# A change to a kernel

A Trainium2 kernel in raw Bass. Each change is traced through the code before it is run; then its result is given, and at the end why.

## The inputs

From the reference program:

~~~python
kernel_name = 'mk_decoder_preln_d1_seqx_r8_5a46d4'
~~~

The reference program's inputs, by name, type and shape:

~~~text
x: float32 [32, 128, 128]
ctx_1024: float32 [32, 128, 128]
L0_attn_W_attn: float32 [384, 128]
L0_attn_b_attn: float32 [384]
L0_attn_W_proj: float32 [128, 128]
L0_attn_b_proj: float32 [128]
L0_xattn_Wk: float32 [128, 128]
L0_xattn_Wv: float32 [128, 128]
L0_xattn_bv: float32 [128]
L0_xattn_Wq: float32 [128, 128]
L0_xattn_bq: float32 [128]
L0_xattn_Wo: float32 [128, 128]
L0_xattn_bo: float32 [128]
L0_ffn_router_w: float32 [8, 128]
L0_ffn_w_gate: float32 [8, 128, 256]
L0_ffn_w_up: float32 [8, 128, 256]
L0_ffn_w_down: float32 [8, 256, 128]
L0_ffn_sw_gate: float32 [128, 256]
L0_ffn_sw_up: float32 [128, 256]
L0_ffn_sw_down: float32 [256, 128]
L0_ffn_gate_w: float32 [1, 128]
~~~

## The kernel

This version passes the check below. Parts that the changes do not touch are left out, as marked.

~~~python
from contextlib import ExitStack
import concourse.bass as bass
from concourse import mybir
fp32 = mybir.dt.float32
fp32r = mybir.dt.float32r
bf16 = mybir.dt.bfloat16
u32 = mybir.dt.uint32
ALU = mybir.AluOpType
ACT = mybir.ActivationFunctionType
AX = mybir.AxisListType
B = 32
T = 128
C = 128
# ... lines 14 to 16 left out
NG = B // GB
HJ = 4
# ... lines 19 to 21 left out
VW = 32
E = 8
FF = 256
NE = E + 1
FT = FF // 128
EPS = 1e-5
QSCALE = HD ** -0.5
XSCALE = C ** -0.5
MASKED = -3.0e38
HIDDEN = -1.0e30
REG = B * T + T
TILES = 2 * B + E - 1
SPARE = E - 1
XROWS = E * REG + SPARE * T
TRASH = 2 * B * T
RW = 132
RK = 33
AHEAD = 3
XL = 16
GATES_AFTER = 2
# ... lines 42 to 47 stand in the diff
        ("turn_x2", 18, None, None),
        ("turn_max", 25, None, None),
# ... lines 50 to 60 stand in the diff
        ("scores", -4, None, None),
        ("xout", -10, None, None),
        ("turn_ffn", -11, None, None),
        ("xscores", -9, None, None),
        ("turn_x2", -8, None, None),
        ("turn_y", -7, None, None),
        ("values", -6, None, None),
        ("scores_t", -5, None, None),
        ("project_v", -2, None, None),
        ("router", -11, None, None),
        ("attn_out", -7, None, None),
        ("gate_up", -42, None, None),
        ("tall_sums", -6, None, None),
        ("turn_xprobs", -9, None, None),
        ("ranks", -15, None, 0),
        ("turn_x", 0, None, 0),
# ... lines 77 to 127 left out
LATE = {"weights": NJ, "split": 2, "gate_up": 1}
# ... lines 129 to 152 left out
        bank = BANK[name][item[2]] if name == "project" else BANK[name]
# ... lines 154 to 163 left out
def build(nc, x, ctx_in, W_attn, b_attn, W_proj, b_proj, Wk, Wv, bv, Wq, bq, Wo, bo, router_w,
          w_gate, w_up, w_down, sw_gate, sw_up, sw_down, gate_w, rope, lo_sign, out):
    ctx = ExitStack()
    with ctx:
        def sb(name, shape, dt=fp32):
            return ctx.enter_context(nc.sbuf_tensor(name, shape, dt))
        def sem(name):
            return ctx.enter_context(nc.semaphore(name))
# ... lines 172 to 175 left out
        qk = sb("qk", [128, 2, 2, GB * T])
# ... lines 177 to 179 left out
        wide = sb("wide", [128, 2 * E * 2 * FF], fp32r)
        k_heads = wide[:, 0:2 * HJ * GB * T].bitcast(fp32).rearrange("p (g i t) -> p g i t", g=2, i=HJ)
        q_heads = wide[:, 2 * HJ * GB * T:].bitcast(fp32).rearrange("p (g i t) -> p g i t", g=2, i=HJ)
        wgu_hi = wide[:, 0:E * 2 * FF].rearrange("p (e f) -> p e f", e=E)
        wgu_lo = wide[:, E * 2 * FF:].rearrange("p (e f) -> p e f", e=E)
# ... lines 185 to 198 left out
        ctx_t = sb("ctx_t", [T, 4, C])
# ... lines 200 to 225 left out
        wgs_hi = sb("wgs_hi", [128, 2 * FF], fp32r)
        wgs_lo = sb("wgs_lo", [128, 2 * FF], fp32r)
# ... lines 228 to 235 left out
        ident = sb("ident", [128, 128])
# ... lines 237 to 256 left out
        wd = sb("wd", [128, NE, FT, C])
        flat = probs[:].rearrange("p r h t -> p (r h t)")
        raw = flat[:, 0:12 * C].rearrange("p (k c) -> p k c", c=C)
        wa = raw[:, 0:3, :]
        wsq = raw[:, 3:8, :]
        bcol = raw[:, 8:10, :]
        h_all = flat[:, 0:2 * FT * 512].rearrange("p (r f t) -> p r f t", r=2, f=FT)
        silu = flat[:, 2 * FT * 512:3 * FT * 512].rearrange("p (f t) -> p f t", f=FT)
        kcol = sb("kcol", [T, 1])
        ids = sb("ids", [T, 1], u32)
        ramps = sb("ramps", [T, 32], u32)
        wgs_raw = flat[:, 3072:3072 + 2 * FF]
        ramp32 = sb("ramp32", [T, 32])
        ypair = x3T[:].rearrange("p (b c) -> p b c", b=B)
        wgu_raw = [m[:, 0:4 * 2 * FF].rearrange("p (e f) -> p e f", e=4) for m in (vst[:].rearrange("p u h v -> p (u h v)"), flat)]
        xload = sb("xload", [T, XL, RW])
        xload_i = xload[:].bitcast(u32)
        padrow = sb("padrow", [T, E + SPARE, RW])
        padrow_i = padrow[:].bitcast(u32)
        xe_hi = xe[:, 0]
# ... lines 277 to 292 stand in the diff
        out_written = sem("out_written")
        filled = [sem(f"bank_filled{i}") for i in range(len(SLOT))]
        drained = [sem(f"bank_drained{i}") for i in range(len(SLOT))]
        set_filled = [sem(f"set_filled{i}") for i in range(4)]; set_drained = [sem(f"set_drained{i}") for i in range(4)]
        const_ready = sem("const_ready"); arranged = sem("arranged"); pool_step = sem("pool_step"); setup_done = sem("setup_done")
        dve_step = sem("dve_step"); heads_cleared = sem("heads_cleared"); ones_set = sem("ones_set"); act_step = sem("act_step")
        x_stats = sem("x_stats"); x_rstd = sem("x_rstd"); x_centred = sem("x_centred"); x_normed = sem("x_normed")
        x_part = sem("x_part"); x_ln = sem("x_ln");
        xbias_added = sem("xbias_added")
        k_placed = [sem("k_placed0"), sem("k_placed1")]; q_placed = [sem("q_placed0"), sem("q_placed1")]
        scored = sem("scored"); maxed = sem("maxed"); copied = sem("copied"); scored_t = sem("scored_t")
        max_placed = sem("max_placed"); exped = sem("exped")
        y_inverse = sem("y_inverse")
        x1_part = sem("x1_part"); x1_stats = sem("x1_stats"); x1_ln = sem("x1_ln"); x1_rstd = sem("x1_rstd")
        x1b_ready = sem("x1b_ready"); xn2_ready = sem("xn2_ready"); xneg_ready = sem("xneg_ready")
        x_inverse = sem("x_inverse")
        x2_part = sem("x2_part"); x2_stats = sem("x2_stats"); x2_ln = sem("x2_ln"); x2_rstd = sem("x2_rstd");
        xn3_ready = sem("xn3_ready");
        topped = sem("topped"); centred = sem("centred"); route_exped = sem("route_exped")
        ranked = sem("ranked"); routed = sem("routed"); scattered = [[sem(f"scattered{p}{u}") for u in range(GB)] for p in range(2)]
        rows_copied = sem("rows_copied"); pool_const = sem("pool_const"); padded = sem("padded"); pad_in = sem("pad_in")
        tables = sem("tables"); table_ready = sem("table_ready"); pad_ready = sem("pad_ready")
        tabled = sem("tabled"); route_step = sem("route_step"); consts_cast = sem("consts_cast"); wgs_in = sem("wgs_in")
        wgs_split = sem("wgs_split"); wgu_hi_done = sem("wgu_hi_done"); wgu_split = sem("wgu_split")
        xb_split = sem("xb_split"); xb_hi_done = sem("xb_hi_done")
        gate_done = sem("gate_done"); up_done = sem("up_done"); silu_done = sem("silu_done"); h_ready = sem("h_ready")
        down_done = sem("down_done"); mixed = sem("mixed")
        xloaded = [sem(f"xloaded{i}") for i in range(XL)]
# ... lines 321 to 327 stand in the diff
            def __init__(self, engine):
                self.engine = engine
                self.passed = {}
            def ge(self, s, n):
                if n > self.passed.get(s, 0):
                    self.engine.wait_ge(s, n)
                    self.passed[s] = n
            def bank_free(self, item):
                slot, n = FILL[item]
                bank, first, width = SLOT[slot]
                if n == 0:
                    self.ge(set_drained[bank], 1)
                self.ge(drained[slot], n)
                return PM[bank][:, first:first + width]
            def bank_filled(self, item):
                slot, n = FILL[item]
                bank, first, width = SLOT[slot]
                self.ge(filled[slot], n + 1)
                return PM[bank][:, first:first + width], drained[slot]
# ... lines 347 to 351 left out
            def scores_free(self, item):
# ... lines 353 to 362 left out
                return [SC[score_bank(item, j)] for j in range(NJ)]
# ... lines 364 to 369 left out
        def _(sp):
            w = Waits(sp)
            sp.dma_start(res[:, 0:GB, :], x[0:GB].rearrange("b t c -> t b c")).then_inc(x_in[0], 16)
            sp.dma_start(wa, W_attn.rearrange("(k p) c -> p k c", p=128)).then_inc(w_in, 16)
            sp.dma_start(cols[:, 0:1], b_attn[2 * C:3 * C].rearrange("(p a) -> p a", a=1)).then_inc(w_in, 16)
            sp.dma_start(cols[:, 1:2], bv.rearrange("(p a) -> p a", a=1)).then_inc(w_in, 16)
            sp.dma_start(cols[:, 2:3], bq.rearrange("(p a) -> p a", a=1)).then_inc(w_in, 16)
            sp.dma_start(rows[:, 0, :], b_proj.rearrange("(a n) -> a n", a=1)).then_inc(w_in, 16)
            sp.dma_start(rows[:, 1, :], bo.rearrange("(a n) -> a n", a=1)).then_inc(w_in, 16)
            sp.dma_start(rows[:, 2:4, :], b_attn[0:2 * C].rearrange("(a k n) -> a k n", a=1, k=2)).then_inc(w_in, 16)
            sp.dma_start(rope4[:], rope[0:HD // 2]).then_inc(w_in, 16)
            sp.dma_start(res[:, GB:B, :], x[GB:B].rearrange("b t c -> t b c")).then_inc(x_in[1], 16)
            for u in range(4):
                sp.dma_start(ctx_t[:, u, :], ctx_in[u]).then_inc(ctx_loaded[u], 16)
            for e in range(NE):
                sp.dma_start(wd[:, e, :, :], (w_down[e] if e < E else sw_down).rearrange("(k p) c -> p k c", p=128))\
                    .then_inc(wd_in, 16)
            for k, m in enumerate((sw_gate, sw_up)):
                sp.dma_start(wgs_raw[:, k * FF:(k + 1) * FF], m).then_inc(wgs_in, 16)
            def turn_x2(b):
# ... lines 390 to 392 left out
                sp.dma_start(ctx_t[:, b % 4, :], ctx_in[b + 4])\
                    .then_inc(ctx_loaded[b % 4], 16)
            def project(g, n):
                w.bank_read(("project", g, n))
                if g < 2:
                    sp.wait_ge(heads_cleared, 2 * g + n + 1)
                w.ge(scored_t, NJ * GB * (g - 1))
                heads, placed = ((k_heads, k_placed), (q_heads, q_placed))[n]
                for i in range(HJ):
                    sp.dma_start(heads[i:128:HJ, g % 2, i, :], qk[i:128:HJ, g % 2, 1 - n, :]).then_inc(placed[g % 2], 16)
            def turn_max(b):
                w.bank_read(("turn_max", b))
                w.ge(scored_t, NJ * (b - 1))
                sp.dma_start(max_row[0:128:32, b % 2, :].rearrange("p (i t) -> p i t", i=HJ).bitcast(fp32),
# ... lines 407 to 409 left out
            for e in range(E):
                for k, m in enumerate((w_gate[e], w_up[e])):
                    sp.dma_start(wgu_raw[e // 4][:, e % 4, k * FF:(k + 1) * FF], m).then_inc(wgu_in[e // 4], 16)
            sp.wait_ge(pad_ready, 2)
            for j in range(SPARE):
                sp.dma_start(xs[E * REG + j * T:E * REG + (j + 1) * T, :], padrow[:, E + j, :]).then_inc(pad_in, 16)
            sp.wait_ge(pad_in, 16 * SPARE)
            sp.wait_ge(tables, 1)
            for e in range(E):
                row = sp.value_load(padpos[0:1, e:e + 1], min_val=0, max_val=XROWS - T)
                sp.dma_start(xs[bass.ds(row, T), :], padrow[:, e, :]).then_inc(padded, 16)
            for u in range(GB):
                sp.wait_ge(scattered[0][u], 16 * 2 * NG // 2)
                sp.wait_ge(scattered[1][u], 16 * 2 * NG // 2)
            sp.wait_ge(padded, 16 * E)
# ... lines 425 to 435 stand in the diff
                    .then_inc(y_loaded[g], 16)
            for g in range(NG):
                sp.wait_ge(y_both, g + 1)
                sp.dma_start(out[g * GB:(g + 1) * GB].rearrange("b t c -> t b c"), res[:, g * GB:(g + 1) * GB, :])\
                    .then_inc(out_written, 16)
            sp.wait_ge(out_written, 16 * NG)
        @block.gpsimd
        def _(pool):
            w = Waits(pool)
            steps = [0]
            def step(ins):
                steps[0] += 1
                ins.then_inc(pool_step, 1)
                pool.wait_ge(pool_step, steps[0])
            def norm_x_rows(g):
# ... lines 451 to 453 left out
                pool.tensor_tensor(xn1[:], part, mv1[:, :, 0:1].broadcast_to([T, GB, C]), ALU.subtract).then_inc(x_centred, 1)
                w.ge(x_centred, g + 1)
                pool.tensor_tensor(xn1[:], xn1[:], rs1[:].rearrange("p (u a) -> p u a", a=1).broadcast_to([T, GB, C]), ALU.mult)\
# ... lines 457 to 466 left out
            diagonal(ident)
# ... lines 468 to 506 left out
            def scatter(b, k):
                g, u = b // GB, b % GB
                w.ge(routed, g + 1)
                pool.indirect_dma_start(out=xs, out_offset=bass.IndirectOffsetOnAxis(ap=posu[:, g % 2, k, u:u + 1], axis=0),
                                        in_=xrow[:, g % 2, k, u, :], in_offset=None).then_inc(scattered[g % 2][u], 16)
            def attn_out(b):
                w.bank_read(("attn_out", b))
                w.bank_read(("xout", b - 4))
                pool.tensor_tensor(x1b[:, b % 4, :], x1[:, b % 4, :], bias2[:], ALU.add).then_inc(x1b_ready, 1)
            def weights(n):
                if n == 0:
                    pool.memset(padrow[:], 0.0).then_inc(pad_ready, 1)
                    pool.wait_ge(pad_ready, 1)
                    pool.iota(padrow_i[:, :, C + 1], pattern=[[T, E + SPARE]], base=TRASH, channel_multiplier=1).then_inc(pad_ready, 1)
            w.run("POOL", {"norm_x": norm_x,
                   "attn_out": attn_out, "scatter": scatter, "weights": weights})
# ... lines 523 to 529 stand in the diff
                pool.tensor_tensor(ypair[:, g * GB:(g + 1) * GB, :], yload[:, g * GB:(g + 1) * GB, 0:C],
                                   yload[:, g * GB:(g + 1) * GB, C:2 * C], ALU.add).then_inc(y_paired, 1)
        @block.tensor
        def _(pe):
            w = Waits(pe)
            pe.wait_ge(const_ready, FIRST_CONSTS)
            pe.wait_ge(w_in, 16 * W_LOADS)
            for k in range(3):
                pe.transpose(PM[0][:, k * C:(k + 1) * C], wa[:, k, :], ident[:])
            pe.transpose(PM[0][:, 3 * C:4 * C], wsq[:, 0, :], ident[:]).then_inc(set_filled[0], 1)
            pe.transpose(PM[1][:, 0:C], wsq[:, 4, :], ident[:])
            pe.transpose(PM[1][:, C:C + NE], wr[:], ident[0:NE, 0:NE])
            pe.wait_ge(arranged, 2)
            for k in range(2):
                mm = pe.matmul(PM[1][:, 2 * C + k:2 * C + k + 1], brow[:, k, :], one_row[:, 0:1], start=True, stop=True)
            mm.then_inc(set_filled[1], 1)
            pe.matmul(PM[2][:, 0:C], wsq[:, 3, :], wsq[:, 1, :], start=True, stop=True)
            pe.matmul(PM[2][:, C:C + 1], wsq[:, 1, :], cols[:, 2:3], start=True, stop=True)
            pe.matmul(PM[2][:, 2 * C:4 * C], rope_rows[:], rope4[:].rearrange("p k t -> p (k t)"), start=True, stop=True).then_inc(set_filled[2], 1)
# ... lines 549 to 551 left out
            pe.matmul(PM[3][:, 0:C], wsq[:, 2, :], woT[:], start=True, stop=True)
            pe.matmul(PM[3][:, C:2 * C], bcol[:, 0, :], wpT[:], start=True, stop=False)
            pe.matmul(PM[3][:, C:2 * C], one_row[:], rows[:, 0, :], start=False, stop=True)
            pe.matmul(PM[3][:, 2 * C:3 * C], bcol[:, 1, :], woT[:], start=True, stop=False)
            pe.matmul(PM[3][:, 2 * C:3 * C], one_row[:], rows[:, 1, :], start=False, stop=True).then_inc(set_filled[3], 1)
            def turn_x(g):
                bank = w.bank_free(("turn_x", g))
                w.ge(x_normed, g + 1)
                for u in range(GB):
                    mm = pe.transpose(bank[:, u * T:(u + 1) * T], xn1[:, u, :], ident[:])
                mm.then_inc(put_bank(("turn_x", g)), 1)
# ... lines 563 to 575 left out
            def scores(b):
# ... lines 577 to 580 left out
                for j in range(NJ):
                    r = slice(32 * j, 32 * (j + 1))
                    pe.matmul(bank[j][:], qk[r, g % 2, 0, ts], k_heads[r, g % 2, :, ts], start=True, stop=True)
                if b == 0:
                    pe.wait_ge(const_ready, CONSTS)
                for j in range(NJ):
                    r = slice(32 * j, 32 * (j + 1))
                    for a in range(4):
                        keys = T - 32 * a
                        mm = pe.matmul(bank[j][32 * a:32 * (a + 1), :].rearrange("p (i t) -> p i t", i=HJ)[:, :, 32 * a:], ident16[r, r],
                                       causal[r, 0, a, 32 * a:].rearrange("p (i t) -> p i t", i=1).broadcast_to([32, HJ, keys]),
                                       start=False, stop=True, skip_group_check=True)
                    mm.then_inc(scored, 1)
            def turn_max(b):
                bank = w.bank_free(("turn_max", b))
                w.ge(maxed, NJ * (b + 1))
                pe.transpose(bank[0:NH, 0:T], negmax[:, b % 2, :], ident[:]).then_inc(put_bank(("turn_max", b)), 1)
            def scores_t(b):
# ... lines 599 to 606 left out
                for j in range(NJ):
                    r = slice(32 * j, 32 * (j + 1))
                    pe.matmul(bank[j][:], qk[r, g % 2, 1, ts], q_heads[r, g % 2, :, ts], start=False, stop=True)
                for j in range(NJ):
                    r = slice(32 * j, 32 * (j + 1))
                    for a in range(4):
                        last = 32 * (a + 1)
                        mm = pe.matmul(bank[j][32 * a:last, :].rearrange("p (i t) -> p i t", i=HJ)[:, :, 0:last], ident16[r, r],
                                       causal[r, 1, a, 0:last].rearrange("p (i t) -> p i t", i=1).broadcast_to([32, HJ, last]),
                                       start=False, stop=True, skip_group_check=True)
                    mm.then_inc(scored_t, 1)
            def values(b):
# ... lines 619 to 621 left out
                for j in range(NJ):
                    for i in range(HJ):
                        h = j * HJ + i
                        mm = pe.matmul(bank[VW * i:VW * (i + 1), j * T:(j + 1) * T], vst[:, b % 4, h, :],
                                       probs[:, b % 2, h, :], start=True, stop=True, skip_group_check=True)
                mm.then_inc(put_bank(("values", b)), 1)
            def tall_sums(b):
                bank = w.bank_free(("tall_sums", b))
                w.bank_read(("values", b))
                for j in range(NJ):
                    mm = pe.transpose(bank[:, j * T:(j + 1) * T], yu[:, j * T:(j + 1) * T], ident[:])
                mm.then_inc(put_bank(("tall_sums", b)), 1)
            def turn_y(b):
                bank = w.bank_free(("turn_y", b))
                w.bank_read(("tall_sums", b))
                pe.transpose(bank[:, 0:T], yn[:], ident[:]).then_inc(put_bank(("turn_y", b)), 1)
# ... lines 638 to 641 left out
            def turn_x2(b):
# ... lines 643 to 645 left out
                pe.transpose(bank[:, 0:T], xn2[:], ident[:])
                pe.transpose(bank[:, T:2 * T], ctx_t[:, b % 4, :], ident[:])\
# ... lines 648 to 659 left out
            def turn_xprobs(b):
                bank = w.bank_free(("turn_xprobs", b))
                w.bank_read(("xscores", b))
                pe.transpose(bank[:, 0:T], xprobs[:], ident[:]).then_inc(put_bank(("turn_xprobs", b)), 1)
            def xout(b):
                bank = w.bank_free(("xout", b))
                w.bank_read(("turn_xprobs", b))
                pe.matmul(bank[:, 0:C], xprobsT[:], cm[:, b % 2, :], start=True, stop=True)\
                    .then_inc(put_bank(("xout", b)), 1)
            def turn_ffn(b):
                bank = w.bank_free(("turn_ffn", b))
                w.ge(xn3_ready, b + 1)
                pe.transpose(bank[:, 0:T], xrow[:, (b // GB) % 2, 0, b % GB, 0:C], ident[:]).then_inc(put_bank(("turn_ffn", b)), 1)
            def router(b):
                bank = w.bank_free(("router", b))
                w.bank_read(("turn_ffn", b))
                pe.matmul(bank[:, 0:NE], x3T[:, b * T:(b + 1) * T], wrT[:], start=True, stop=True).then_inc(put_bank(("router", b)), 1)
            def ranks(g):
                bank = w.bank_free(("ranks", g))
                w.ge(ranked, g + 1)
                nxt = cum[:, (g + 1) % 2, 0, :]
# ... lines 681 to 698 stand in the diff
                            mm = pe.matmul(dst[:], a[:, col:col + 128], m[:, k, :], start=(r == 0), stop=(r == 2))
                        mm.then_inc(done, 1)
            def down(g):
                pe.wait_ge(h_ready, FT * (g + 1))
                if g == 0:
                    pe.wait_ge(wd_in, 16 * NE)
                    for k in range(len(SLOT)):
                        pe.wait_ge(drained[k], FILLS[k])
                w.ge(mixed, g - 1)
                if g == AHEAD:
                    pe.wait_ge(xe_y, TILES)
                for f in range(FT):
                    for t in range(GB):
                        mm = pe.matmul(PM[g % 2][:, t * C:(t + 1) * C], h_all[:, g % 2, f, t * T:(t + 1) * T],
                                       wd[:, E, f, :], start=(f == 0 and t == 0), stop=(f == FT - 1 and t == GB - 1),
                                       skip_group_check=True)
                mm.then_inc(down_done, 1)
            w.run("PE", dict(turn_x=turn_x, project=project, project_v=project_v, scores=scores, turn_max=turn_max, scores_t=scores_t,
                       values=values, tall_sums=tall_sums, turn_y=turn_y, attn_out=attn_out, turn_x2=turn_x2,
                       xproject=xproject, xscores=xscores, turn_xprobs=turn_xprobs, xout=xout, turn_ffn=turn_ffn,
                       router=router, ranks=ranks, gate_up=gate_up))
            for g in range(1, AHEAD):
                gate_up(g)
                down(g - 1)
            pe.wait_ge(tables, 2)
            for k in range(2):
                mm = pe.matmul(PM[2][0:1, k * 128:(k + 1) * 128], tab[:, 2 + k, 0:1], ident[:], start=True, stop=True)
            mm.then_inc(tabled, 1)
# ... lines 727 to 758 stand in the diff
            expert = {}
            regs = [[pe.alloc_register(f"expert{p}{k}") for k in range(4)] for p in range(QUADS)]
            def load_experts(i):
                quad = regs[i // 4 % QUADS]
                pe.reg_load(quad, tabrow[0:1, 0, i:i + 4])
                for k in range(4):
                    expert[i + k] = pe.snap(quad[k], min_val=0, max_val=E - 1)
            load_experts(0)
            for s in range(TILES + DOWNS_AFTER):
                if s < TILES:
                    turn(s)
                if 0 <= s - GATES_AFTER < TILES:
                    gates(s - GATES_AFTER, expert[s - GATES_AFTER])
                if s % 4 == 3 and s + 1 < TILES:
# ... lines 773 to 784 stand in the diff
            w = Waits(act)
            for n, m in enumerate((W_proj, Wo, Wq, Wk, Wv)):
                act.dma_start(wsq[:, (0, 4, 3, 1, 2)[n], :], m).then_inc(w_in, 16)
            act.dma_start(wr[0:E, :], router_w).then_inc(w_in, 16)
            act.dma_start(wr[E:NE, :], gate_w).then_inc(w_in, 16)
            act.preload_act_table_set("natural_log_exp_and_others")
            def turn_max(b):
                bank, drain = w.bank_filled(("turn_max", b))
                w.ge(max_placed, 16 * b)
                act.activation(max_rows[:], bank[0:NH, 0:T], ACT.Copy).then_inc(drain, 1)
            def rstd_x(g):
                w.ge(x_stats, g + 1)
                if g == 0:
                    act.wait_ge(const_ready, FIRST_CONSTS)
                act.activation(ln1[:], mv1[:, :, 1], ACT.Ln, bias=eps[:, 0:1]).then_inc(x_ln, 1)
                w.ge(x_ln, g + 1)
                act.activation(rs1[:], ln1[:], ACT.Exp, scale=-0.5).then_inc(x_rstd, 1)
            def turn_x(g):
# ... lines 803 to 805 left out
                act.activation(xT[:, g % 2, :], bank[:], ACT.Copy).then_inc(drain, 1)
            def project_v(b):
# ... lines 808 to 810 left out
                act.activation(vst[:, b % 4, :, 0:HD], bank[:, 0:C].rearrange("p (h d) -> p h d", d=HD), ACT.Copy)\
                    .then_inc(drain, 1)
            def copy(b, j):
                w.ge(scored, NJ * b + j + 1)
                w.ge(maxed, NJ * (b - 1) + j + 1)
                act.activation(s_copy[:, j - 2, :], SC[score_bank(("scores", b), j)][:], ACT.Copy).then_inc(copied, 1)
            def exps(b, j):
                w.ge(scored_t, NJ * b + j + 1)
                act.activation(probs[:, b % 2, j * HJ:(j + 1) * HJ, :].rearrange("p a t -> p (a t)"),
                               SC[score_bank(("scores_t", b), j)][:], ACT.Exp)\
                    .then_inc(exped, 1)
            def values(b):
                bank, drain = w.bank_filled(("values", b))
                w.bank_read(("tall_sums", b - 1))
                act.activation(yu[:], bank[:], ACT.Copy).then_inc(drain, 1)
            def turn_y(b):
                bank, drain = w.bank_filled(("turn_y", b))
                w.bank_read(("attn_out", b - 1))
                act.activation(ynT[:], bank[:, 0:T], ACT.Copy).then_inc(drain, 1)
# ... lines 830 to 834 left out
            def turn_x2(b):
                bank, drain = w.bank_filled(("turn_x2", b))
                act.activation(xcT[:, b % 2].rearrange("p a t -> p (a t)"), bank[:, 0:2 * T], ACT.Copy).then_inc(drain, 1)
            def xproject(b):
# ... lines 839 to 841 left out
                act.activation(cm[:, b % 2, :], bank[:, T:2 * T], ACT.Copy).then_inc(drain, 1)
# ... lines 843 to 848 left out
            def turn_xprobs(b):
                bank, drain = w.bank_filled(("turn_xprobs", b))
                w.bank_read(("xout", b - 1))
                act.activation(xprobsT[:], bank[:, 0:T], ACT.Copy).then_inc(drain, 1)
# ... lines 853 to 857 left out
            def turn_ffn(b):
                bank, drain = w.bank_filled(("turn_ffn", b))
                act.activation(x3T[:, b * T:(b + 1) * T], bank[:, 0:T], ACT.Copy).then_inc(drain, 1)
# ... lines 861 to 863 left out
            def split(g):
                w.ge(up_done, FT * (g - 1))
                act.activation(xT_hi[:, g % 2, :], x3T[:, g * GB * T:(g + 1) * GB * T], ACT.Copy).then_inc(xb_hi_done, 1)
            def silus(g):
                for f in range(FT):
                    act.wait_ge(gate_done, FT * g + f + 1)
                    w.ge(h_ready, FT * (g - 1) + f + 1)
                    act.activation(silu[:, f, :], PS[f][:], ACT.Silu).then_inc(silu_done, 1)
            def weights(n):
                for e in (2 * n, 2 * n + 1):
                    act.wait_ge(wgu_in[e // 4], 16 * 2 * 4)
                    act.wait_ge(scored_t, NJ * B)
                    act.activation(wgu_hi[:, e, :], wgu_raw[e // 4][:, e % 4, :], ACT.Copy).then_inc(wgu_hi_done, 1)
            w.run("ACT", dict(turn_max=turn_max, copy=copy, rstd_x=rstd_x, turn_x=turn_x, project_v=project_v, exps=exps,
                       values=values, turn_y=turn_y, rstd_xattn=rstd_xattn, turn_x2=turn_x2,
                       xproject=xproject, xscores=xscores, turn_xprobs=turn_xprobs, rstd_ffn=rstd_ffn, turn_ffn=turn_ffn,
                       route=route, weights=weights, split=split))
            for g in range(AHEAD):
                silus(g)
                if g + 2 <= AHEAD:
                    split(g + 2)
# ... lines 885 to 899 stand in the diff
                if 0 <= s - DOWNS_AFTER - 1 < TILES:
                    keep_y(s - DOWNS_AFTER - 1)
                if 0 <= s - GATES_AFTER < TILES:
                    gated(s - GATES_AFTER)
            for g in range(AHEAD, NG):
                if g + 1 < NG:
                    split(g + 1)
                silus(g)
        @block.vector
        def _(dve):
            w = Waits(dve)
            steps = [0]
            def step(ins):
                steps[0] += 1
                ins.then_inc(dve_step, 1)
                dve.wait_ge(dve_step, steps[0])
            def group_stats(g):
                if g == 0:
                    dve.wait_ge(x_in[0], 16)
                elif g == 1:
# ... lines 920 to 936 left out
            dve.tensor_copy(rope_rows[:].rearrange("p (n d i) -> p n d i", n=2 * NJ, i=HJ),
                            ident[0:HD // 2, 0:HD // 2].rearrange("p (n d i) -> p n d i", n=1, i=1)
# ... lines 939 to 941 left out
            dve.tensor_copy(woT[:], PM[1][:, 0:C])
            dve.tensor_copy(bqk[:], PM[1][:, 2 * C:2 * C + 2])
            dve.tensor_copy(wrT[:], PM[1][:, C:C + NE]).then_inc(set_drained[1], 1)
            dve.wait_ge(set_filled[0], 1)
            for k in range(2):
                dve.tensor_copy(wqk[:, k, :].rearrange("p (r d i) -> p r d i", r=NJ, i=HJ),
                                PM[0][:, k * C:(k + 1) * C].rearrange("p (r i d) -> p r d i", r=NJ, i=HJ))
            dve.tensor_copy(wvT[:], PM[0][:, 2 * C:3 * C])
            dve.tensor_copy(wpT[:], PM[0][:, 3 * C:4 * C]).then_inc(set_drained[0], 1)
            dve.wait_ge(set_filled[2], 1)
            dve.tensor_scalar(wA[:], PM[2][:, 0:C], XSCALE, None, ALU.mult)
            dve.tensor_copy(ropes[:].rearrange("p k t -> p (k t)"), PM[2][:, 2 * C:4 * C])
            dve.tensor_scalar(bqA[:], PM[2][:, C:C + 1], XSCALE, None, ALU.mult).then_inc(set_drained[2], 1)
            dve.wait_ge(set_filled[3], 1)
            dve.tensor_copy(wM[:], PM[3][:, 0:C])
            dve.tensor_copy(bias1[:], PM[3][:, C:2 * C])
            dve.tensor_copy(bias2[:], PM[3][:, 2 * C:3 * C]).then_inc(set_drained[3], 1)
            dve.wait_ge(set_drained[3], 1)
            dve.memset(rsum[:], 0.0).then_inc(setup_done, 1)
            def late_setup():
# ... lines 962 to 966 left out
                dve.tensor_tensor(wgs_lo[:], wgs_raw, wgs_hi[:].bitcast(fp32), ALU.subtract).then_inc(wgs_split, 1)
# ... lines 968 to 970 left out
            def project(g, n):
# ... lines 972 to 974 left out
                dve.scalar_tensor_tensor(out=qk[:, g % 2, col, :].rearrange("p (u t) -> p u t", u=GB),
                                         in0=bank[:].rearrange("p (u t) -> p u t", u=GB), scalar=bqk[:, col:col + 1],
                                         in1=ropes[:, col, :].rearrange("p (a t) -> p a t", a=1).broadcast_to([128, GB, T]),
                                         op0=ALU.add, op1=ALU.mult).then_inc(drain, 1)
# ... lines 979 to 984 left out
            def row_max(b, j):
                if j < 2:
                    w.ge(scored, NJ * b + j + 1)
                    part = SC[score_bank(("scores", b), j)][:]
# ... lines 989 to 995 left out
            def tall_sums(b):
# ... lines 997 to 1001 left out
                dve.tensor_tensor(yn[:].rearrange("p (h d) -> p h d", d=HD), heads[:, :, 0:HD],
                                  ysum[:].rearrange("p (h a) -> p h a", a=1).broadcast_to([T, NH, HD]), ALU.mult)\
# ... lines 1004 to 1017 left out
            def norm_xattn(b):
                w.ge(x1_rstd, b + 1)
                w.bank_read(("turn_x2", b - 1))
                dve.tensor_scalar(xn2[:], x1[:, b % 4, :], mv2[:, 0:1], rs2[:, 0:1], ALU.subtract, ALU.mult)\
                    .then_inc(xn2_ready, 1)
            def norm_ffn(b):
# ... lines 1024 to 1026 left out
                dve.tensor_scalar(xrow[:, g % 2, 0, u, 0:C], res[:, b, :], mv3[:, 0:1], rs3[:, 0:1], ALU.subtract, ALU.mult)\
# ... lines 1028 to 1035 left out
            def xout(b):
# ... lines 1037 to 1039 left out
                dve.scalar_tensor_tensor(out=one(b), in0=bank[:, 0:C], scalar=xinv[:, 0:1], in1=x1b[:, b % 4, :],
                                         op0=ALU.mult, op1=ALU.add).then_inc(drain, 1)
# ... lines 1042 to 1058 left out
            def route(g):
# ... lines 1060 to 1062 left out
                dve.tensor_scalar(mx9[:, :, E:NE], glog[:, g * GB:(g + 1) * GB].rearrange("p (u a) -> p u a", a=1), -1.0, None, ALU.mult)
                dve.tensor_tensor(mx9[:, :, 0:E], m8, m8[:, :, 0:1].broadcast_to([T, GB, E]), ALU.subtract).then_inc(centred, 1)
# ... lines 1065 to 1084 left out
                for k in range(2):
                    dve.tensor_tensor(xrow[:, p, k, :, C:C + 1], mx9[:, :, k:k + 1], rinv[:].rearrange("p (u a) -> p u a", a=1), ALU.mult)
            def ranks(g):
                p = g % 2
                bank, drain = w.bank_filled(("ranks", g))
                if g == NG - 1:
# ... lines 1091 to 1093 left out
                for k in range(2):
                    ins = dve.tensor_tensor(sel[:, k], sel[:, k], rank[:], ALU.mult)
# ... lines 1096 to 1101 left out
                if g == NG - 1:
# ... lines 1103 to 1106 left out
            def table():
                cnt, end, ek, off = (tab[:, k, :] for k in range(4))
                rstep(dve.tensor_tensor(cmp32,
                                        cnt.rearrange("p (e a) -> p e a", a=1).broadcast_to([T, E, 32]),
                                        ramp32[:].rearrange("p (a k) -> p a k", a=1).broadcast_to([T, E, 32]), ALU.is_gt))
                rstep(dve.reduce_sum(cnt, cmp32, axis=AX.X))
# ... lines 1113 to 1116 left out
                rstep(dve.tensor_tensor(rank[:, 1, :], rank[:, 0, :], cnt, ALU.mult))
                dve.reduce_sum(ek[:, 0:1], rank[:, 0, :], axis=AX.X)
                rstep(dve.reduce_sum(off[:, 0:1], rank[:, 1, :], axis=AX.X))
                rstep(dve.tensor_tensor(off[:, 0:1], kcol[:], off[:, 0:1], ALU.subtract))
                rstep(dve.tensor_scalar(off[:, 0:1], off[:, 0:1], float(T), None, ALU.mult))
                rstep(dve.scalar_tensor_tensor(out=off[:, 0:1], in0=ek[:, 0:1], scalar=float(REG), in1=off[:, 0:1],
                                               op0=ALU.mult, op1=ALU.add))
                dve.tensor_scalar(ek[:, 0:1], ek[:, 0:1], float(E - 1), None, ALU.min).then_inc(tables, 1)
            def split(g):
                dve.wait_ge(xb_hi_done, g + 1)
                w.ge(up_done, FT * (g - 1))
                dve.tensor_tensor(xT_lo[:, g % 2, :], x3T[:, g * GB * T:(g + 1) * GB * T], xT_hi[:, g % 2, :].bitcast(fp32), ALU.subtract)\
                    .then_inc(xb_split, 1)
            def hidden(g):
                for f in range(FT):
                    dve.wait_ge(silu_done, FT * g + f + 1)
                    dve.wait_ge(up_done, FT * g + f + 1)
                    w.ge(down_done, g - 1)
                    dve.tensor_tensor(h_all[:, g % 2, f, :], silu[:, f, :], PT[f][:], ALU.mult).then_inc(h_ready, 1)
            def mix(g):
                dve.wait_ge(down_done, g + 1)
                for t in range(GB):
                    part = res[:, g * GB + t, :]
                    ins = dve.scalar_tensor_tensor(out=part, in0=PM[g % 2][:, t * C:(t + 1) * C], scalar=cwg[:, g * GB + t:g * GB + t + 1],
                                                   in1=part, op0=ALU.mult, op1=ALU.add)
                ins.then_inc(mixed, 1)
            def weights(n):
                for e in (2 * n, 2 * n + 1):
                    dve.wait_ge(wgu_hi_done, e + 1)
                    dve.tensor_tensor(wgu_lo[:, e, :], wgu_raw[e // 4][:, e % 4, :], wgu_hi[:, e, :].bitcast(fp32), ALU.subtract)\
                        .then_inc(wgu_split, 1)
            w.run("DVE", dict(norm_x_stats=norm_x_stats, turn_x=turn_x, project=project, row_max=row_max, tall_sums=tall_sums, attn_out=attn_out, norm_xattn=norm_xattn, norm_ffn=norm_ffn, xscores=xscores,
                       turn_xprobs=turn_xprobs, xout=xout, router=router, route=route, ranks=ranks, weights=weights, split=split))
            dve.wait_ge(wgu_split, E)
            hidden(0)
            table()
            for g in range(1, AHEAD):
                if g + 1 <= AHEAD:
                    split(g + 1)
                hidden(g)
                mix(g - 1)
            dve.wait_ge(tabled, 1)
            dve.tensor_copy(tabrow[:].rearrange("p k t -> p (k t)"), PM[2][0:1, 0:2 * 128]).then_inc(table_ready, 1)
# ... lines 1160 to 1175 stand in the diff
                if 0 <= s - TURN_H_AFTER < TILES:
                    keep_hT(s - TURN_H_AFTER)
                if 0 <= s - GATES_AFTER < TILES:
                    hidden_x(s - GATES_AFTER)
            def add_y(g):
                dve.wait_ge(y_paired, g + 1)
                part = res[:, g * GB:(g + 1) * GB, :]
                dve.tensor_tensor(part, part, ypair[:, g * GB:(g + 1) * GB, :], ALU.add).then_inc(y_both, 1)
            for g in range(AHEAD, NG):
                if g + 1 < NG:
                    split(g + 1)
                hidden(g)
                if g > AHEAD:
                    mix(g - 1)
                    if g - 1 - AHEAD < AHEAD:
                        add_y(g - 1 - AHEAD)
            mix(NG - 1)
            dve.wait_ge(mixed, NG)
            for g in range(min(AHEAD, NG - AHEAD - 1), NG):
# ... lines 1195 to 1223 left out
~~~

## The check

Each version is built for the chip and then run in the instruction-level simulator with its race detector on. The run must end, and the outputs must be finite and agree with the reference within bounds. A version can fail by a data race, a semaphore race, a deadlock, NaN or inf, wrong values, a read of memory that it has not written, or a refusal by the build. The simulator fills memory that was never written with NaN and refuses most reads of bytes that still belong to an earlier tile. The race detector takes semaphore waits and drains, with what follows from them, as order. Queue order serves between TensorE's matmuls and transposes, except in the row-tile case below; on another engine it does not order a compute instruction's write after an earlier compute instruction's read, whatever the distance. It also counts as data races, when nothing orders them, two engines on one PSUM bank and 32-partition quadrant, reads included; two matmuls from different row tiles of one tiling mode into one bank and quadrant; and two Pool instructions in which different Q7 cores both read or both write the same 16 partitions, the cores being counted from each operand's start partition. A wait on an engine's compute instruction covers its earlier compute instructions. Most reads of SBUF or PSUM bytes last written under another tensor's name are refused, padding included.

## Change 1, to the kernel above

~~~diff
--- before.py
+++ after.py
@@ -42,6 +42,8 @@
 TURN_H_AFTER = 4
 DOWNS_AFTER = 6
 QUADS = 3
+DEEP = 4
+YB = 8
 ORDER = {
     "SP": [
         ("project", 26, 1, 0),
@@ -50,11 +52,11 @@
         ("project", 27, 0, 0),
     ],
     "POOL": [
-        ("scatter", -1, 0, None),
+        ("scatter", -3, 0, None),
         ("weights", -24, None, None),
         ("attn_out", 6, None, None),
         ("norm_x", 16, None, 0),
-        ("scatter", -1, 1, None),
+        ("scatter", -3, 1, None),
     ],
     "PE": [
         ("turn_max", -5, None, None),
@@ -277,16 +279,23 @@
         xe_lo = xe[:, 1]
         yload = wide[:, 0:B * 2 * C].bitcast(fp32).rearrange("p (b r) -> p b r", b=B)
         vflat = vst[:].rearrange("p u h v -> p (u h v)")
-        xsilu = vflat[:, 0:768].rearrange("p (n f) -> p n f", n=3)
-        xh = vflat[:, 768:1536].rearrange("p (n f) -> p n f", n=3)
-        xhT = flat[:, 3 * FT * 512:3 * FT * 512 + 768].rearrange("p (n f) -> p n f", n=3)
-        ybuf = ctx_t
-        cmp32 = vflat[:, 1536:1536 + E * 32].rearrange("p (e k) -> p e k", e=E)
+        xsilu = vflat[:, 0:DEEP * FF].rearrange("p (n f) -> p n f", n=DEEP)
+        xh = vflat[:, DEEP * FF:2 * DEEP * FF].rearrange("p (n f) -> p n f", n=DEEP)
+        xhT = flat[:, 3 * FT * 512:3 * FT * 512 + DEEP * FF].rearrange("p (n f) -> p n f", n=DEEP)
+        qflat = qk[:].rearrange("p g n t -> p (g n t)")
+        ybuf = qflat[:, 0:YB * C].rearrange("p (n c) -> p n c", n=YB)
+        cmp32 = qflat[:, YB * C:YB * C + E * 32].rearrange("p (e k) -> p e k", e=E)
         xs = nc.dram_tensor("xs", (XROWS, RW), fp32).ap()
         ys = nc.dram_tensor("ys", (TRASH + (E + SPARE) * T, C), fp32).ap()
         SC = [ctx.enter_context(nc.psum_tensor(f"ps_scores{i}", [T, 512], fp32)) for i in range(SCORE_BANKS)]
         PS, PT = SC[0:2], SC[2:4]
         PM = [ctx.enter_context(nc.psum_tensor(f"ps_shared{i}", [T, 512], fp32)) for i in range(8 - SCORE_BANKS)] + SC[4:]
+        def turn_slot(i):
+            return PM[i % 2][:, i // 2 % 2 * T:(i // 2 % 2 + 1) * T]
+        def y_slot(i):
+            return PM[i % 2][:, 2 * T + i // 2 % 2 * C:2 * T + (i // 2 % 2 + 1) * C]
+        def h_slot(i):
+            return PM[2 + i % 2][:, i // 2 % 2 * FF:(i // 2 % 2 + 1) * FF]
         x_in = [sem("x_in0"), sem("x_in1")]
         w_in = sem("w_in"); wd_in = sem("wd_in"); wgu_in = [sem("wgu_in0"), sem("wgu_in1")]
         ctx_loaded = [sem(f"ctx_loaded{i}") for i in range(4)]
@@ -321,7 +330,7 @@
         xe_turned = sem("xe_turned"); xe_hi_done = sem("xe_hi_done"); xe_split = sem("xe_split")
         xe_gated = sem("xe_gated"); xe_silu = sem("xe_silu"); xe_h = sem("xe_h"); xe_h_turned = sem("xe_h_turned")
         xe_hT = sem("xe_hT"); xe_downed = sem("xe_downed"); xe_y = sem("xe_y")
-        y_written = [sem(f"y_written{i}") for i in range(4)]
+        y_written = [sem(f"y_written{i}") for i in range(YB)]
         y_loaded = [sem(f"y_loaded{i}") for i in range(NG)]; y_paired = sem("y_paired"); y_both = sem("y_both")
         block = ctx.enter_context(nc.Block())
         class Waits:
@@ -425,11 +434,11 @@
             sp.wait_ge(table_ready, 1)
             for i in range(TILES):
                 if i >= XL:
-                    sp.wait_ge(y_written[(i - XL) % 4], 16 * ((i - XL) // 4 + 1))
+                    sp.wait_ge(y_written[(i - XL) % YB], 16 * ((i - XL) // YB + 1))
                 row = sp.value_load(tabrow[0:1, 1, i:i + 1], min_val=0, max_val=XROWS - T)
                 sp.dma_start(xload[:, i % XL, :], xs[bass.ds(row, T), :]).then_inc(xloaded[i % XL], 16)
-            for k in range(4):
-                sp.wait_ge(y_written[k], 16 * len(range(k, TILES, 4)))
+            for k in range(YB):
+                sp.wait_ge(y_written[k], 16 * len(range(k, TILES, YB)))
             for g in range(NG):
                 sp.dma_start(yload[:, g * GB:(g + 1) * GB, :],
                              ys[g * GB * T * 2:(g + 1) * GB * T * 2, :].rearrange("(u t k) c -> t u (k c)", u=GB, t=T))\
@@ -523,7 +532,7 @@
             for i in range(TILES):
                 pool.wait_ge(xe_y, i + 1)
                 pool.indirect_dma_start(out=ys, out_offset=bass.IndirectOffsetOnAxis(ap=xload_i[:, i % XL, C + 1:C + 2], axis=0),
-                                        in_=ybuf[:, i % 4, :], in_offset=None).then_inc(y_written[i % 4], 16)
+                                        in_=ybuf[:, i % YB, :], in_offset=None).then_inc(y_written[i % YB], 16)
             for g in range(NG):
                 pool.wait_ge(y_loaded[g], 16)
                 pool.wait_ge(xb_split, g + 1)
@@ -681,18 +690,17 @@
                 pe.matmul(bank[:, 0:GB * E], tri16[:], selb[:].rearrange("p u e -> p (u e)"), start=True, stop=False)
                 pe.matmul(bank[:, 0:GB * E], ones16[:], cum[:, g % 2].rearrange("p u e -> p (u e)"), start=False, stop=True)
                 pe.matmul(bank[:, GB * E:GB * E + E], ones16[:], nxt, start=True, stop=True).then_inc(put_bank(("ranks", g)), 1)
-            def gate_up(g):
+            def gate_up(g, parts=range(FT)):
                 k = g % 2
-                pe.wait_ge(xb_split, g + 1)
+                w.ge(xb_split, g + 1)
                 if g == 0:
                     pe.wait_ge(wgs_split, 1)
                     pe.wait_ge(maxed, NJ * B)
                     pe.wait_ge(copied, 2 * B)
                     pe.wait_ge(exped, NJ * B)
                 if g == AHEAD:
-                    pe.wait_ge(xe_h, TILES)
-                    pe.wait_ge(xe_split, TILES)
-                for f in range(FT):
+                    w.ge(xe_h, TILES)
+                for f in parts:
                     w.ge(h_ready, FT * (g - 1) + f + 1)
                     for dst, col, done in ((PS[f], f * 128, gate_done), (PT[f], FF + f * 128, up_done)):
                         for r, (a, m) in enumerate(((wgs_hi, xT_hi), (wgs_hi, xT_lo), (wgs_lo, xT_hi))):
@@ -727,32 +735,30 @@
             down(AHEAD - 1)
             def turn(i):
                 pe.wait_ge(xloaded[i % XL], 16 * (i // XL + 1))
-                w.ge(xe_split, i - 1)
-                if i < 2:
-                    pe.wait_ge(h_ready, FT * AHEAD)
-                pe.transpose(PT[i % 2][:, 0:T], xload[:, i % XL, 0:C], ident[:]).then_inc(xe_turned, 1)
+                w.ge(xe_split, i - DEEP + 1)
+                w.ge(mixed, AHEAD)
+                pe.transpose(turn_slot(i), xload[:, i % XL, 0:C], ident[:]).then_inc(xe_turned, 1)
             def gates(i, e):
                 w.ge(xe_split, i + 1)
-                w.ge(xe_h, i - 1)
+                w.ge(xe_h, i - DEEP + 1)
                 if i == 0:
                     pe.wait_ge(wgu_split, E)
+                    w.ge(h_ready, FT * AHEAD)
                 for r, (a, m) in enumerate(((xe_hi, wgu_hi), (xe_hi, wgu_lo), (xe_lo, wgu_hi))):
-                    mm = pe.matmul(PS[i % 2][:], a[:, i % 4, :], m[:, bass.ds(e, 1), :].rearrange("p a f -> p (a f)"),
+                    mm = pe.matmul(SC[i % DEEP][:], a[:, i % 4, :], m[:, bass.ds(e, 1), :].rearrange("p a f -> p (a f)"),
                                    start=(r == 0), stop=(r == 2))
                 mm.then_inc(xe_gated, 1)
             def turn_h(i):
                 w.ge(xe_h, i + 1)
-                w.ge(xe_hT, i - 1)
+                w.ge(xe_hT, i - DEEP + 1)
                 for f in range(FT):
-                    mm = pe.transpose(PM[2 + i % 2][:, f * 128:(f + 1) * 128], xh[:, i % 3, f * 128:(f + 1) * 128], ident[:])
+                    mm = pe.transpose(h_slot(i)[:, f * 128:(f + 1) * 128], xh[:, i % DEEP, f * 128:(f + 1) * 128], ident[:])
                 mm.then_inc(xe_h_turned, 1)
             def downs(i, e):
                 w.ge(xe_hT, i + 1)
-                w.ge(xe_y, i - 1)
-                if i < 2:
-                    pe.wait_ge(mixed, AHEAD)
+                w.ge(xe_y, i - DEEP + 1)
                 for f in range(FT):
-                    mm = pe.matmul(PM[i % 2][:, 0:C], xhT[:, i % 3, f * 128:(f + 1) * 128],
+                    mm = pe.matmul(y_slot(i), xhT[:, i % DEEP, f * 128:(f + 1) * 128],
                                    wd[:, bass.ds(e, 1), f, :].rearrange("p a c -> p (a c)"), start=(f == 0), stop=(f == FT - 1))
                 mm.then_inc(xe_downed, 1)
             pe.wait_ge(table_ready, 1)
@@ -773,12 +779,14 @@
                     load_experts(s + 1)
                 if 0 <= s - TURN_H_AFTER < TILES:
                     turn_h(s - TURN_H_AFTER)
+                if s == TILES + DOWNS_AFTER - 2:
+                    gate_up(AHEAD, range(1))
                 if 0 <= s - DOWNS_AFTER < TILES:
                     downs(s - DOWNS_AFTER, expert.pop(s - DOWNS_AFTER))
-            for g in range(AHEAD, NG):
+            gate_up(AHEAD, range(1, FT))
+            for g in range(AHEAD + 1, NG):
                 gate_up(g)
-                if g > AHEAD:
-                    down(g - 1)
+                down(g - 1)
             down(NG - 1)
         @block.scalar
         def _(act):
@@ -885,15 +893,15 @@
             def round_x(i):
                 act.wait_ge(xe_turned, i + 1)
                 w.ge(xe_gated, i - 3)
-                act.activation(xe_hi[:, i % 4, :], PT[i % 2][:, 0:T], ACT.Copy).then_inc(xe_hi_done, 1)
+                act.activation(xe_hi[:, i % 4, :], turn_slot(i), ACT.Copy).then_inc(xe_hi_done, 1)
             def gated(i):
                 act.wait_ge(xe_gated, i + 1)
-                w.ge(xe_h, i - 2)
-                act.activation(xsilu[:, i % 3, :], PS[i % 2][:, 0:FF], ACT.Silu).then_inc(xe_silu, 1)
+                w.ge(xe_h, i - DEEP + 1)
+                act.activation(xsilu[:, i % DEEP, :], SC[i % DEEP][:, 0:FF], ACT.Silu).then_inc(xe_silu, 1)
             def keep_y(i):
                 act.wait_ge(xe_downed, i + 1)
-                w.ge(y_written[i % 4], 16 * (i // 4))
-                act.activation(ybuf[:, i % 4, :], PM[i % 2][:, 0:C], ACT.Copy).then_inc(xe_y, 1)
+                w.ge(y_written[i % YB], 16 * (i // YB))
+                act.activation(ybuf[:, i % YB, :], y_slot(i), ACT.Copy).then_inc(xe_y, 1)
             for s in range(TILES + DOWNS_AFTER + 1):
                 if s < TILES:
                     round_x(s)
@@ -1160,16 +1168,16 @@
             mix(AHEAD - 1)
             def rest(i):
                 dve.wait_ge(xe_hi_done, i + 1)
-                dve.tensor_tensor(xe_lo[:, i % 4, :], PT[i % 2][:, 0:T], xe_hi[:, i % 4, :].bitcast(fp32), ALU.subtract).then_inc(xe_split, 1)
+                dve.tensor_tensor(xe_lo[:, i % 4, :], turn_slot(i), xe_hi[:, i % 4, :].bitcast(fp32), ALU.subtract).then_inc(xe_split, 1)
             def hidden_x(i):
                 dve.wait_ge(xe_silu, i + 1)
-                w.ge(xe_h_turned, i - 2)
-                dve.scalar_tensor_tensor(out=xh[:, i % 3, :], in0=xsilu[:, i % 3, :], scalar=xload[:, i % XL, C:C + 1],
-                                         in1=PS[i % 2][:, FF:2 * FF], op0=ALU.mult, op1=ALU.mult).then_inc(xe_h, 1)
+                w.ge(xe_h_turned, i - DEEP + 1)
+                dve.scalar_tensor_tensor(out=xh[:, i % DEEP, :], in0=xsilu[:, i % DEEP, :], scalar=xload[:, i % XL, C:C + 1],
+                                         in1=SC[i % DEEP][:, FF:2 * FF], op0=ALU.mult, op1=ALU.mult).then_inc(xe_h, 1)
             def keep_hT(i):
                 dve.wait_ge(xe_h_turned, i + 1)
-                w.ge(xe_downed, i - 2)
-                dve.tensor_copy(xhT[:, i % 3, :], PM[2 + i % 2][:, 0:FF]).then_inc(xe_hT, 1)
+                w.ge(xe_downed, i - DEEP + 1)
+                dve.tensor_copy(xhT[:, i % DEEP, :], h_slot(i)).then_inc(xe_hT, 1)
             for s in range(TILES + TURN_H_AFTER + 1):
                 if s < TILES:
                     rest(s)
~~~

### Trace

1. The diff, hunk by hunk.
- `DEEP = 4`, `YB = 8` are new.
- POOL order: both `scatter` offsets go from -1 to -3.
- SBUF views: `xsilu`, `xh` (in `vst`) and `xhT` (in `probs`) go from 3 to 4 slots. `ybuf` moves from `ctx_t` to `qk`, 8 slots. `cmp32` moves from `vst` to `qk`.
- PSUM: `turn_slot(i)` and `y_slot(i)` lie in `PM[i % 2]`; `h_slot(i)` lies in `PM[2 + i % 2]`.
- `y_written` grows from 4 to 8 semaphores; the SP waits and the Pool scatter index by `YB`.
- `gate_up` takes `parts`, and drops `pe.wait_ge(xe_split, TILES)` at `g == AHEAD`.
- PE `turn`, `gates`, `turn_h`, `downs`: new targets, waits at `i - DEEP + 1`; `gates` writes `SC[i % DEEP]`; the `mixed` wait moves to `turn`, the `h_ready` wait to `gates(0)`.
- `gate_up(AHEAD, range(1))` is issued inside the `s` loop, the rest after it.
- ACT `round_x`, `gated`, `keep_y` and DVE `rest`, `hidden_x`, `keep_hT`: new slots and waits.

2. Slots by hand. A bank is `[T, 512]` fp32, and T = C = 128, FF = 256.
- `turn_slot`: i=0 is `PM[0][:, 0:128]`, i=1 `PM[1][:, 0:128]`, i=2 `PM[0][:, 128:256]`, i=3 `PM[1][:, 128:256]`, i=4 repeats i=0.
- `y_slot`: i=0 is `PM[0][:, 256:384]`, i=2 `PM[0][:, 384:512]`.
- `h_slot`: i=0 is `PM[2][:, 0:256]`, i=1 `PM[3][:, 0:256]`, i=2 `PM[2][:, 256:512]`.

All slices are in bounds and span 128 partitions, so all four quadrants. Tiles i and i+2 share a bank at different columns. The Trainium skill, page "PSUM — Partial Sum Buffer", states that two engines on one bank and quadrant collide even at disjoint columns, and that guards go by bank, not by address. The check counts such a pair as a data race.

3. Does `turn(2)` wait for the readers of tile 0 in `PM[0]`? The PE loop runs `turn(s)` first and `gates(s - GATES_AFTER, ...)` after it, with `GATES_AFTER = 2`.
- s=0: `turn(0)` waits on `xloaded[0] >= 16` and `mixed >= 3`; `w.ge(xe_split, -3)` emits nothing, since `ge` needs `n > 0`. It writes `PM[0][:, 0:128]` and takes `xe_turned` to 1.
- s=1: `turn(1)` writes `PM[1]`, with `w.ge(xe_split, -2)` empty.
- s=2: `turn(2)` waits on `xloaded[2] >= 16`; `w.ge(xe_split, 2 - 4 + 1)` is -1, empty. It writes `PM[0][:, 128:256]`.
- Only then does `gates(0)` run `w.ge(xe_split, 1)`.

The readers: ACT `round_x(0)` waits on `xe_turned >= 1` and reads `turn_slot(0)`. DVE `rest(0)` waits on `xe_hi_done >= 1` and reads the same slice. Before the change `w.ge(xe_split, i - 1)` gave 1 at i=2, which put `turn(2)` behind `rest(0)` and so behind `round_x(0)`.

4. Does any other wait of `turn(2)` carry that order? `xloaded[2]` comes from the SP load, which for i < XL = 16 has no `y_written` wait; the last wait before it, on `table_ready`, precedes `turn(0)`. `mixed >= 3` was passed at `turn(0)`. `load_experts` is called at `s % 4 == 3`, and `turn_h` and `downs` start at s=4 and s=6. In the other direction, `round_x(0)` waits for `xe_turned >= 1` only, not 3, and `w.ge(xe_gated, -3)` is empty. So the TensorE write of `PM[0][:, 128:256]` and the ScalarE and VectorE reads of `PM[0][:, 0:128]` have no semaphore between them. This holds on every schedule, at tile 2.

5. Middle trip, s=10. `turn(10)` writes `PM[0][:, 128:256]`. The last `xe_split` value the PE has passed is 8, from `gates(7)` at s=9, and `turn(10)` itself asks for 7. `rest(8)`, which reads `PM[0][:, 0:128]`, makes the count 9, so the pair is open again. The same s runs `downs(4)` into `PM[0][:, 256:384]`, after `w.ge(xe_y, 1)`. `keep_y(2)` reads `PM[0][:, 384:512]` and makes `xe_y` 3, which that wait does not reach. On the last trips, `downs(70)` asks for `xe_y >= 67` while `keep_y(68)` shares its bank.

6. `h_slot`. `turn_h(2)` writes `PM[2][:, 256:512]` after `w.ge(xe_h, 3)`. The DVE loop ends each s with `keep_hT(s - 4)` and then `hidden_x(s - 2)`, so at s=4 `keep_hT(0)` precedes `hidden_x(2)`. A wait on an engine's compute instruction covers its earlier compute instructions, so `xe_h >= 3` covers the read of `PM[2][:, 0:256]`. This sharing is closed by `w.ge(xe_h, i + 1)`.

7. Accumulation bits. `downs(i)` issues its two matmuls back to back with `start=(f == 0)`, and no transpose falls between them in PE order, so the values in `y_slot` are not disturbed by `turn`.

8. `SC[i % 4]`. `gates(4)` rewrites `SC[0]` after `xe_h >= 1`, which is `hidden_x(0)`, itself after `xe_silu >= 1`. `gates(0)` waits on `h_ready >= 6`, which covers the last shared-expert reads of `PS` and `PT`. `hidden_x(i)` reads after `gated(i)`, so ACT and DVE do not meet. `gate_up(AHEAD, range(1))` waits on `xe_h >= 71`; `rest` no longer reads `PT`, so the dropped `xe_split` wait guards nothing there. At s = 71 + 6 - 2 = 75, DVE has what `hidden_x(70)` needs: `xe_h_turned >= 67`, issued at s=70. `xb_split >= 4` comes from `split(3)` before the expert loop. No cycle forms.

9. SBUF views. `xhT` covers `flat` columns 3072 to 4096, and `wgu_raw` already views 2048 of them, while `probs` is indexed `[:, b % 2, h, :]`. `xh` ends at column 2048 of `vflat`, the width that `wgu_raw[0]` takes of `vst`. The declarations of `probs`, `vst` and `GB` are left out, so the sizes of `flat` and `qflat` cannot be formed. `ybuf` slot i % 8 is written by `keep_y(i)` after `y_written[i % 8] >= 16 * (i // 8)`; for i=8 that is 16, the scatter of tile 0. `cmp32` is written by `table()` before its read, after `wgu_split >= E`, which follows `scored_t >= NJ * B`. The final SP waits are 16·9 for k=0 to 6 and 16·8 for k=7, 71 tiles in all.

10. The `scatter` offsets are interpreted by lines left out; their effect is not traced.

11. Weighing. The SBUF slots, the `SC` rotation, `h_slot` and the `y_written` counts close on printed lines. The sharing of `PM[0]` and `PM[1]` does not: `turn(2)` writes `PM[0]` unordered with `round_x(0)` and `rest(0)`, and `downs` against `keep_y` repeats the fault later. The first pair is certain on every schedule and comes at the start of the expert phase. The version is expected to fail there with a PSUM bank conflict, reported as a data race.

Verdict before the run: it fails with a data race (chance of passing: 3 in 100).

### Result

The version failed with a data race.

~~~text
PsumBankConflict: PSUM bank conflict (core 0): PE WRITE(ps_shared0) and the earlier DVE READ(ps_shared0) both use PSUM bank 4, partitions 0-31, and nothing orders them: the earlier instruction is DVE instruction #950 and engine PE is only synchronized with DVE instructions through #949.
Prior Instruction I-12940 : DVE TensorTensor wait:S[xe_hi_done]>=1 out=[dt.float32r@xe_set+512:[[1024, 128], [1, 128]]] in=[dt.float32@ps_shared0_set:[[512, 128], [1, 128]], dt.float32@xe_set:[[1024, 128], [1, 128]]] op=AluOpType.subtract  update:S[xe_split]++1
Current Instruction I-5751 :  PE Matmult wait:S[xloaded2]>=16 out=[dt.float32@ps_shared0_set+128:[[512, 128], [1, 128]]] in=[dt.float32@ident_set:[[128, 128], [1, 128]], dt.float32@xload_set+264:[[2112, 128], [1, 128]]] start_tensor_calc=True stop_tensor_calc=True is_transpose=True tile_size=(128, 128) tile_position=(0, 0)  update:S[xe_turned]++1
~~~

## Trying a fix

Steps 3 and 4 found this: `I-5751`, waiting `xloaded2` >= 16 and writing column 128, is `turn(2)`; `I-12940`, DVE #950, is `rest(0)`. Step 5 adds `downs` against `keep_y`. Bank-sized waits are needed; separate `y` and `h` banks also keep ACT's `keep_y` off DVE's `rest`.

~~~diff
--- before.py
+++ after.py
@@ -294,7 +294,7 @@
             return PM[i % 2][:, i // 2 % 2 * T:(i // 2 % 2 + 1) * T]
         def y_slot(i):
-            return PM[i % 2][:, 2 * T + i // 2 % 2 * C:2 * T + (i // 2 % 2 + 1) * C]
+            return PM[3][:, i % 4 * C:(i % 4 + 1) * C]
         def h_slot(i):
-            return PM[2 + i % 2][:, i // 2 % 2 * FF:(i // 2 % 2 + 1) * FF]
+            return PM[2][:, i % 2 * FF:(i % 2 + 1) * FF]
         x_in = [sem("x_in0"), sem("x_in1")]
         w_in = sem("w_in"); wd_in = sem("wd_in"); wgu_in = [sem("wgu_in0"), sem("wgu_in1")]
@@ -736,5 +736,5 @@
             def turn(i):
                 pe.wait_ge(xloaded[i % XL], 16 * (i // XL + 1))
-                w.ge(xe_split, i - DEEP + 1)
+                w.ge(xe_split, i - 1)
                 w.ge(mixed, AHEAD)
                 pe.transpose(turn_slot(i), xload[:, i % XL, 0:C], ident[:]).then_inc(xe_turned, 1)
@@ -751,5 +751,5 @@
             def turn_h(i):
                 w.ge(xe_h, i + 1)
-                w.ge(xe_hT, i - DEEP + 1)
+                w.ge(xe_hT, i)
                 for f in range(FT):
                     mm = pe.transpose(h_slot(i)[:, f * 128:(f + 1) * 128], xh[:, i % DEEP, f * 128:(f + 1) * 128], ident[:])
@@ -757,5 +757,5 @@
             def downs(i, e):
                 w.ge(xe_hT, i + 1)
-                w.ge(xe_y, i - DEEP + 1)
+                w.ge(xe_y, i)
                 for f in range(FT):
                     mm = pe.matmul(y_slot(i), xhT[:, i % DEEP, f * 128:(f + 1) * 128],
~~~

`turn(i)` now follows `rest(i - 2)`, `turn_h(i)` follows `keep_hT(i - 1)` and `downs(i)` follows `keep_y(i - 1)`, so each bank is read out before its next write. The tightest wait is the last: `keep_y(i - 1)` stands at s = i + 6 behind `round_x(i + 6)`, whose `turn` precedes `downs(i)`, so no cycle forms. `SC` keeps four banks and the SBUF slots stay `DEEP`. The remaining risk is the moved views and the `scatter` offsets, which rest on left-out lines. Chance of passing: 82 in 100.

The patched version passed the check.

The pass confirms that the five patched lines order the sharing of the shared banks; the patched version was not run on a chip. The patch cures the fault. It gives up `DEEP`-distance waits in `turn`, `turn_h` and `downs`, and the two-bank spread of `y_slot` and `h_slot`: `downs(i)` can no longer overlap `keep_y(i - 1)`, nor `turn_h(i)` overlap `keep_hT(i - 1)`. Step 6 had found the old `h_slot` sharing ordered by `w.ge(xe_h, i + 1)`; its move into one bank frees `PM[3]` for `y_slot` and mends no fault of its own. No line was tested alone.

## Why change 1 failed

The deciding rule is in the Trainium skill, "PSUM — Partial Sum Buffer": two engines on one bank and quadrant collide even at disjoint columns, with error status 1004 and mostly wrong reads. A chip would be harmed when the two overlap in time (not run). Before the change, `w.ge(xe_split, i - 1)` held each `turn` behind the reads of the tile two before, which is the distance that two banks allow.

The trace in hindsight. Steps 3 and 4 decided it, and they hold. Step 9 goes wrong on the sizes: `qflat` can be sized, since `split` copies `GB * T` columns into `xT_hi[:, g % 2, :]`, which `gate_up` multiplies into a 512-column bank. So `GB` is 4, `qk` has 2048 columns, and `cmp32` ends at 1280. `flat` can be bounded as well: the 32-partition slices `r` of 128 partitions make `NJ` 4, so `probs` holds 16 heads of 128 columns for each value of `b % 2`, at least 4096 columns, where `xhT` ends. The 2048 columns that `wgu_raw` views are columns 0 to 2048 of `flat`, not columns of `xhT`. Step 4 named both readers of tile 0; the message settles that the pair reported is the DVE one. Where steps 9 and 10 rested on left-out lines, the pass of the patched version shows that the views and the `scatter` offsets raise nothing in the check. The `downs` against `keep_y` pair of step 5 was never reported: the failing run stopped before it, and the patched version orders it.

To carry over. When a change packs more pipeline slots into one PSUM bank at different columns and loosens the waits to the new depth, list for the first trips which engines last touched that bank and check that the TensorE write is ordered after them, by its own wait or by another that covers them, as `w.ge(xe_h, i + 1)` did in step 6; what has to be ordered goes by the bank, not by the column slot. Two readers on different engines need the same check.
